# A change to a kernel

A Trainium2 kernel in raw Bass. Each change is traced through the code before it is run; then its result is given, and at the end why.

## The inputs

From the reference program:

~~~python
kernel_name = 'mk_adj_ffn_d1_adj_r2_5cd2df'
~~~

The reference program's inputs, by name, type and shape:

~~~text
x: float32 [8, 1024, 128]
adj: int32 [1024, 1024]
L0_gnn_Wq: float32 [128, 128]
L0_gnn_bq: float32 [128]
L0_gnn_Wk: float32 [128, 128]
L0_gnn_bk: float32 [128]
L0_gnn_Wv: float32 [128, 128]
L0_gnn_bv: float32 [128]
L0_gnn_Wo: float32 [128, 128]
L0_gnn_bo: float32 [128]
L0_gnn_gamma: float32 [128]
L0_gnn_beta: float32 [128]
L0_ffn_Wg: float32 [128, 8]
L0_ffn_bg: float32 [8]
L0_ffn_W1: float32 [8, 128, 256]
L0_ffn_b1: float32 [8, 256]
L0_ffn_W2: float32 [8, 256, 128]
L0_ffn_b2: float32 [8, 128]
~~~

## The kernel

This version passes the check below. Parts that the changes do not touch are left out, as marked.

~~~python
import collections
from contextlib import ExitStack
import numpy as np
import concourse.bass as bass
from concourse import mybir
F32 = mybir.dt.float32
BF16 = mybir.dt.bfloat16
I32 = mybir.dt.int32
U32 = mybir.dt.uint32
ALU = mybir.AluOpType
ACT = mybir.ActivationFunctionType
AXIS = mybir.AxisListType
P = 128
BATCH, SEQ, D = 8, 1024, 128
HEADS, DH = 4, 32
EXPERTS, HIDDEN = 8, 256
BLOCK = 512
TILES = BLOCK // P
TOKENS = BATCH * SEQ
BLOCKS = TOKENS // BLOCK
CHUNKS = SEQ // P
STEPS = BLOCKS * CHUNKS
SQUARES = BLOCK // DH
LN_EPS = 1e-5
SCORE_SCALE = 1.0 / float(np.sqrt(DH))
CLIP = 10.0 * float(np.sqrt(DH))
LAG = 2
E_RING = 3
PARTS = 12
PAIRS = [(a, b) for a in range(EXPERTS) for b in range(a + 1, EXPERTS)]
NP = len(PAIRS)
ROOM = TOKENS // P + 1
SPARE = NP * ROOM
ROW = 260
ID_AT = 2 * D
NOWHERE = 1 << 20
FFN_TILES = (TOKENS + NP * (P - 1)) // P
WAY_IN = HIDDEN + 2
WIDE = WAY_IN + HIDDEN
XT_RING, XN_RING, W_RING, H_RING, O_RING = 9, 3, 3, 3, 6
COPIED_ACT = 12
def sure(v):
    return (v + 1) * TILES - NP * (P - 1) // P
GROUPS = [(12, 0, sure(12)), (14, sure(12), sure(14)), (15, sure(14), FFN_TILES)]
REST = len(GROUPS) - 1
GROUP_OF = {at: g for g, (_, at, _) in enumerate(GROUPS)}
MASKED_AT = GROUPS[REST][1]
LONGEST = max(end - at for _, at, end in GROUPS)
SLOTS = FFN_TILES + 2
SPREAD = [0, 1, 4, 9, 15, 22, 32, 34]
SPAN = SPREAD[-1] + 1
LOWEST = -3.0e38
def code_of(a, b):
    return float(SPREAD[a] + SPREAD[b])
def need(eng, sem, value):
    if value > 0:
        eng.wait_ge(sem, value)
LATE = BLOCKS - 2
def is_block(u):
    return 0 <= u < BLOCKS
def done(u):
    return min(max(u + 1, 0), BLOCKS)
def graph_transformer_layer(nc, x, adjT, wqT, bq, wkT, bk, wvT, bv, woT, bo, gamma, beta,
                            wg, bg, w1, b1T, w2, b2, out):
    ctx = ExitStack()
    with ctx:
        def sb(name, shape, dt=F32):
            return ctx.enter_context(nc.sbuf_tensor(name, shape, dt))
        def sem(name):
            return ctx.enter_context(nc.semaphore(name))
        def sems(name, n):
            return [sem(f"{name}_{k}") for k in range(n)]
        def bank(name, shape):
            return ctx.enter_context(nc.psum_tensor(name, shape, F32))
        x_blocks = x.rearrange("b n d -> (b n) d").rearrange("(v t p) d -> v p t d", t=TILES, p=P)
        out_rows = out.rearrange("b n d -> (b n) d")
        sorted_tiles = nc.dram_tensor("sorted_rows", (SPARE + 1, P, ROW), F32).ap()
        sorted_rows = sorted_tiles.rearrange("a p d -> (a p) d")
        ident = sb("ident", [P, P])
        tri = sb("tri", [P, P], BF16)
        all_ones = sb("all_ones", [P, P], BF16)
# ... lines 82 to 91 left out
        W_Q, W_K, W_V, W_O = range(4)
# ... lines 93 to 105 left out
        b2_rep = sb("b2_rep", [P, EXPERTS, D])
        near = sb("near", [P, 6 * SEQ])
        near_u = near[:].bitcast(U32)
        x_in, xn = (near[:, k * SEQ:(k + 1) * SEQ].rearrange("p (a t d) -> p a t d", a=2, t=TILES) for k in (3, 4))
        xnT = near[:, 5 * SEQ:6 * SEQ].rearrange("p (a n) -> p a n", a=2)
        xnT_bo = sb("xnT_bo", [P, 4, BLOCK])
        q_last, k_last = sb("q_last", [P, BLOCK]), sb("k_last", [P, SEQ])
        v_last = sb("v_last", [P, CHUNKS, D])
        qT = [q_last[:], near[:, 0:BLOCK], near[:, BLOCK:2 * BLOCK]]
        kT = [near[:, SEQ:2 * SEQ], k_last[:]]
        v_sb = [near[:, 2 * SEQ:3 * SEQ].rearrange("p (c d) -> p c d", d=D), v_last[:]]
        e = sb("e", [P, E_RING, HEADS, BLOCK])
        ctx_part = sb("ctx_part", [P, PARTS, SQUARES, DH])
# ... lines 119 to 134 left out
        NG = len(GROUPS)
# ... lines 136 to 161 left out
        owner = sb("owner", [NP, NG, LONGEST])
        table = sb("table", [1, FFN_TILES, 4], I32)
        ln = {}
        both = {name: sb(f"ln13_{name}", [P, 2 * TILES, size])
                for name, size in (("mv", 3), ("minus", 1), ("var", 1), ("rstd", 1), ("shift", 1))}
        for n in ("1", "2", "3"):
            if n == "2":
                of = {name: sb(f"ln2_{name}", [P, TILES, size])
                      for name, size in (("mv", 3), ("minus", 1), ("var", 1), ("rstd", 1), ("shift", 1))}
            else:
                at = int(n) // 3 * TILES
                of = {name: both[name][:, at:at + TILES, :] for name in both}
            ln[n] = dict(stats=sb(f"ln{n}_stats", [P, TILES, 6]), **of,
                         s_stats=sem(f"ln{n}_stats_ready"), s_mv=sem(f"ln{n}_mv_ready"),
                         s_minus=sem(f"ln{n}_minus_ready"), s_var=sem(f"ln{n}_var_ready"),
                         s_rstd=sem(f"ln{n}_rstd_ready"), s_shift=sem(f"ln{n}_shift_ready"),
                         s_out=sem(f"ln{n}_out_ready"), name=n)
        scores_ps = bank("scores_ps", [P, HEADS, BLOCK])
        ctx_ps = bank("ctx_ps", [P, BLOCK])
        z_ps = bank("z_ps", [P, BLOCK])
        job_ps = [bank(f"job_ps{k}", [P, BLOCK]) for k in range(2)]
        def turned_x2_ps(v):
            return job_ps[1] if v < LATE - 2 else job_ps[0]
        def rank_ps(v):
            return job_ps[0] if v in (12, 14) else job_ps[1]
        def turned_ps(v):
            return job_ps[1] if v == 1 else job_ps[0]
        def k_ps(v):
            return job_ps[1] if v <= 1 else job_ps[0]
        def v_ps(v):
            return job_ps[1] if v == 1 else job_ps[0]
        def q_ps(v):
            return (ctx_ps, job_ps[1], job_ps[0])[min(v, 2)]
        table_ps = [job_ps[0]] + [job_ps[1]] * (len(GROUPS) - 1)
        twice_ps = table_ps[REST][:, 2 * P:2 * P + GROUPS[REST][2] - GROUPS[REST][1]]
        experts, part_flat = bound_mem[:, 0, :], bound_mem[:, 1, :]
        B2_SPAN = (EXPERTS - 1) * WIDE + D
        b2_pair = sb("b2_pair", [P, B2_SPAN])
        xt_at = [6 * SEQ + (k - XT_RING) * ROW for k in range(XT_RING)]
        e_flat = e[:].rearrange("p a b c -> p (a b c)")
        xT_at = [k * P for k in range(XN_RING)]
        hid_at = [xT_at[-1] + P + k * 4 * P for k in range(H_RING)]
        o_at = [hid_at[-1] + 4 * P + k * D for k in range(O_RING)]
        wc_at = [k * 2 * WAY_IN for k in range(W_RING)]
        x2b_at = [W_RING * 2 * WAY_IN + k * D for k in range(2)]
        x_loaded = sems("x_loaded", 2)
        post_loaded = sems("post_loaded", 2)
# ... lines 209 to 267 left out
        table_filled, table_ready = sem("table_filled"), sem("table_ready")
        xt_loaded = sems("xt_loaded", XT_RING)
        xt_filled = sem("xt_filled")
        xt_turned = sem("xt_turned")
        w_copied, w_copied_act = sem("w_copied"), sem("w_copied_act")
        hidden_pre = sem("hidden_pre")
        hidden_ready = sem("hidden_ready")
        y_ready = sem("y_ready")
        x2b_ready = sem("x2b_ready")
        o_ready = sem("o_ready")
        out_stored = sems("out_stored", XT_RING)
        both_minus, both_rstd = sem("both_minus_ready"), sem("both_rstd_ready")
        HALF0_D = CHUNKS // 2
        block = ctx.enter_context(nc.Block())
        @block.sync
        def _(sp):
            def row(ap, n, parts=P):
                return ap.rearrange("(a n) -> a n", a=1).to_broadcast([parts, n])
            def column(ap):
                return ap.rearrange("(p a) -> p a", a=1)
            def load_x(v):
                need(sp, ln["1"]["s_out"], v - 1)
                sp.dma_start(x_in[:, v % 2], x_blocks[v]).then_inc(x_loaded[v % 2], 16)
# ... lines 291 to 311 left out
            def load_post(v):
                need(sp, x2_ready, v - 1)
                sp.dma_start(x_post[:, v % 2], x_blocks[v]).then_inc(post_loaded[v % 2], 16)
# ... lines 315 to 332 left out
            sp.wait_ge(q_filled, BLOCKS)
            for i in range(FFN_TILES):
                if i in GROUP_OF:
                    g = GROUP_OF[i]
                    sp.wait_ge(table_ready, g + 1)
                    for k in range(3):
                        sp.wait_ge(scattered[k], 16 * TILES * len(range(k, GROUPS[g][0] + 1, 3)))
                if i == XT_RING:
                    load_post(BLOCKS - 1)
                at = sp.value_load(table[0:1, i, 0:1], min_val=0, max_val=SPARE * P)
                r = i % XT_RING
                need(sp, out_stored[r], 16 * (i // XT_RING))
                sp.dma_start(near[:, xt_at[r]:xt_at[r] + ROW], sorted_rows[bass.ds(at, P), :])\
                    .then_inc(xt_loaded[r], 16)
            for r in range(XT_RING):
                sp.wait_ge(out_stored[r], 16 * len(range(r, FFN_TILES, XT_RING)))
        @block.tensor
        def _(pe):
            def scores(s):
# ... lines 352 to 357 left out
                for h in range(HEADS):
                    rows_of = slice(DH * h, DH * (h + 1))
                    ins = pe.matmul(scores_ps[:, h, :], kT[u // 2 % 2][rows_of, j * P:(j + 1) * P],
                                    qT[u % 3][rows_of, :], start=True, stop=True)
                ins.then_inc(score_ready, 1)
            def context(s):
# ... lines 364 to 368 left out
                for h in range(HEADS):
                    rows_of = slice(DH * h, DH * (h + 1))
                    ins = pe.matmul(ctx_ps[rows_of, :], v_sb[u // 2 % 2][:, j, rows_of], e[:, s % E_RING, h, :],
                                    start=True, stop=True)
                ins.then_inc(ctx_ready, 1)
                if j == 0:
                    need(pe, z_turned, u)
                for h in range(HEADS):
                    rows_of = slice(DH * h, DH * (h + 1))
                    ins = pe.matmul(z_ps[rows_of, :], one_column[:, j, :], e[:, s % E_RING, h, :],
                                    start=j == 0, stop=j == CHUNKS - 1, skip_group_check=True)
                ins.then_inc(z_added, 1)
            def turn_xn(v):
                pe.wait_ge(ln["1"]["s_out"], v + 1)
                need(pe, one_hot_ready, done(v - 5))
                if v == 1:
                    pe.wait_ge(k_ready, 1)
                if v == 2:
                    pe.wait_ge(v_ready, 1)
                for t in range(TILES):
                    ins = pe.transpose(turned_ps(v)[:, t * P:(t + 1) * P], xn[:, v % 2, t, :], ident[:])
                ins.then_inc(xnT_filled, 1)
            def keys(v):
                if v == 0:
                    pe.wait_ge(xnT_ready, 1)
                    pe.wait_ge(bias_ready, 1)
                else:
                    pe.wait_ge(xnT_bo_ready, v + 1)
                pe.matmul(k_ps(v)[:], w_proj[:, W_K, :], xnT[:, v % 2, :], start=True, stop=True)\
                    .then_inc(k_filled, 1)
            def values(v):
                pe.wait_ge(k_ready, v + 1)
                if v == 0:
                    pe.wait_ge(xnT_bo_ready, 1)
                for t in range(TILES):
                    cols = slice(t * P, (t + 1) * P)
                    ins = pe.matmul(v_ps(v)[:, cols], xnT[:, v % 2, cols], w_proj[:, W_V, :], start=True, stop=True)
                ins.then_inc(v_filled, 1)
            def queries(v):
                need(pe, v_ready, v + 1 if v else 0)
                pe.matmul(q_ps(v)[:], w_proj[:, W_Q, :], xnT[:, v % 2, :], start=True, stop=True)\
                    .then_inc(q_filled, 1)
            def turn_xn2(v):
# ... lines 412 to 418 left out
                for t in range(TILES):
                    ins = pe.transpose(turned_x2_ps(v)[:, t * P:(t + 1) * P], x_rows[:, v % 3, t, 0:D], ident[:])
                ins.then_inc(xn2T_filled, 1)
            def gate(v):
                pe.wait_ge(xn2T_ready, v + 1)
                need(pe, q_ready, done(v + 4))
                if v == 0:
                    pe.wait_ge(gates_spread, 1)
                for t in range(TILES):
                    ins = pe.matmul(job_ps[0][:, t * SPAN:(t + 1) * SPAN], xn2T[:, t * P:(t + 1) * P], wg_sb[:],
                                    start=True, stop=True)
                ins.then_inc(gate_filled, 1)
            def rank(v):
                pe.wait_ge(one_hot_ready, v + 1)
                if v == 15:
                    pe.wait_ge(table_ready, 2)
                if rank_ps(v) is job_ps[1]:
                    need(pe, ln["2"]["s_out"], done(v if v == 13 else v + 1))
                to = rank_ps(v)[:, 0:(TILES + 1) * NP].rearrange("p (t n) -> p t n", n=NP)
                pe.matmul(to[:, 0:TILES, :], tri[:], one_hot[:], start=True, stop=False, skip_group_check=True)
                pe.matmul(to[:, TILES, :], all_ones[:], one_hot[:, TILES - 1, :], start=False, stop=False,
                          skip_group_check=True)
                for t in range(TILES - 1):
                    pe.matmul(to[:, t + 1:TILES + 1, :], all_ones[:],
                              one_hot[:, t:t + 1, :].to_broadcast([P, TILES - t, NP]),
                              start=False, stop=False, skip_group_check=True)
                if v == 0:
                    pe.wait_ge(ranks_begun, 1)
                before = first_rank[0:1] if v == 0 else totals[:, (v - 1) % 2]
                pe.matmul(to[:], one_row[:], before.to_broadcast([1, TILES + 1, NP]), start=False, stop=True,
                          skip_group_check=True).then_inc(rank_filled, 1)
            def project(v, tiles=range(TILES)):
                pe.wait_ge(ctxT_ready, v + 1)
                need(pe, ranks_ready, done(v - 1 if v == 14 else v - 2))
                if v <= LATE - 2:
                    need(pe, xn2T_ready, v)
                if v == 15:
                    pe.wait_ge(ln["2"]["s_out"], 15)
                pe.wait_ge(xnT_bo_ready, v + 1)
                for t in tiles:
                    cols = slice(t * P, (t + 1) * P)
                    pe.transpose(job_ps[1][:, cols], xnT_bo[:, v % 4, cols], ident[:])
                    ins = pe.matmul(job_ps[1][:, cols], ctxT[:, cols], w_proj[:, W_O, :], start=False, stop=True,
                                    skip_group_check=True)
                if TILES - 1 in tiles:
                    ins.then_inc(proj_filled, 1)
# ... lines 465 to 476 left out
                ins.then_inc(n_col_filled, 1)
            def ends(g):
                pe.wait_ge(t_col_ready, g + 1)
                pe.matmul(table_ps[g][0:NP, 8:9], tri_pairs[:], t_col[:, g:g + 1], start=True, stop=True)\
                    .then_inc(end_filled, 1)
            def lookup(g):
                n = GROUPS[g][2] - GROUPS[g][1]
                pe.wait_ge(owner_ready, g + 1)
                pe.wait_ge(row_of_ready, g + 1)
                to = table_ps[g][0:1, 16:16 + 4 * n].rearrange("a (k i) -> a k i", k=4)
                if g == REST:
                    pe.wait_ge(twice_own_ready, 1)
                    pe.matmul(twice_ps, all_ones[0:NP, :], twice_own[:, 0:n], start=True, stop=True)
                pe.matmul(to[:, 0, :], one_column[0:NP, 0, 0:1], row_of[:, g, 0:n], start=True, stop=True)
                for k in range(3):
                    ins = pe.matmul(to[:, 1 + k, :], offsets[:, k:k + 1], owner[:, g, 0:n], start=True, stop=True)
                ins.then_inc(table_filled, 1)
            def turn_tile(i):
                r = i % XT_RING
                pe.wait_ge(xt_loaded[r], 16 * (i // XT_RING + 1))
                need(pe, xt_turned, i - 1)
                if i == 0:
                    pe.wait_ge(clipped, STEPS)
                pe.transpose(scores_ps[:, 2 + i % 2, 0:P], near[:, xt_at[r]:xt_at[r] + D], ident[:])\
                    .then_inc(xt_filled, 1)
            def first_product(i):
                pe.wait_ge(xt_turned, i + 1)
                need(pe, hidden_ready, 4 * (i - 1))
                xT = e_flat[:, xT_at[i % XN_RING]:xT_at[i % XN_RING] + P]
                for k in range(4):
                    if k % 2 == 0:
                        if i < COPIED_ACT:
                            pe.wait_ge(w_copied_act, 2 * i + 1 + k // 2)
                        else:
                            pe.wait_ge(w_copied, 2 * (i - COPIED_ACT) + 1 + k // 2)
                    at = wc_at[i % W_RING] + k // 2 * WAY_IN + k % 2 * P
                    ins = pe.matmul(scores_ps[:, i % 2, k * P:(k + 1) * P], part_flat[:, at:at + P], xT,
                                    start=True, stop=True)
                ins.then_inc(hidden_pre, 1)
            ways_out = {}
            def load_ways_out(i):
                if i in GROUP_OF:
                    pe.wait_ge(table_ready, GROUP_OF[i] + 1)
                if i == 0:
                    pe.wait_ge(experts_loaded, 16 * 4)
                _, ways_out[i] = nc.values_load_multi_w_load_instructions(
                    table[0:1, i, 1:3], engines=(mybir.EngineType.PE,), min_val=0, max_val=(EXPERTS - 1) * WIDE,
                    skip_runtime_bounds_check_because="a tile has one pair or none, and these are its constants")
            def second_product(i):
                to = (ctx_ps, z_ps)[i % 2][:, 0:D]
                need(pe, o_ready, i - 1)
                if i == 0:
                    pe.wait_ge(ctx_turned, STEPS)
                if i == 1:
                    pe.wait_ge(z_turned, BLOCKS)
                for k in range(4):
                    pe.wait_ge(hidden_ready, 4 * i + k + 1)
                    h_at = hid_at[i % H_RING] + k * P
                    w_out = experts[:, WAY_IN + k % 2 * D:WAY_IN + k % 2 * D + (EXPERTS - 1) * WIDE + D]
                    ins = pe.matmul(to, e_flat[:, h_at:h_at + P], w_out[:, bass.ds(ways_out[i][k // 2], D)],
                                    start=k == 0, stop=k == 3)
                ins.then_inc(y_ready, 1)
            pe.wait_ge(ident_ready, 1)
            pe.wait_ge(proj_loaded, 16 * 8)
            pe.matmul(job_ps[1][:, 0:1], w_proj[:, W_O, :], bv_sb[:], start=True, stop=True).then_inc(bias_filled, 1)
            turn_xn(0)
            keys(0)
            queries(0)
            for u in range(BLOCKS):
                for j in range(CHUNKS):
                    s = u * CHUNKS + j
# ... lines 548 to 597 left out
            for k in range(SLOTS):
                if k < FFN_TILES:
                    turn_tile(k)
                if k < LAG:
# ... lines 602 to 606 left out
                if k == 12:
                    project(15)
                if k == 13:
                    rank(14)
                if k == 16:
                    columns(1)
                if k == 18:
                    ends(1)
                if k == 20:
                    turn_xn2(15)
                if k == 21:
                    lookup(1)
                if k == 23:
                    rank(15)
                if k == 24:
                    columns(2)
                if k == 26:
                    ends(2)
                if k == 29:
                    lookup(2)
                if k >= 2:
                    load_ways_out(k - 2)
                if 1 <= k <= FFN_TILES:
                    first_product(k - 1)
                if k == 2:
                    rank(13)
                if k == 11:
                    gate(14)
                if k == 21:
                    gate(15)
                if k >= 2:
                    second_product(k - 2)
                if k == 2:
                    project(14)
        @block.scalar
        def _(act):
            def exponentials(s):
                act.wait_ge(clipped, s + 1)
                every = e[:, s % E_RING]
                nc.scalar.activation(every, every, ACT.Exp, scale=SCORE_SCALE).then_inc(exp_done, 1)
            def normalise(l, v, dst, src):
                act.wait_ge(l["s_shift"], v + 1)
                for t in range(TILES):
                    ins = nc.scalar.activation(dst[:, t, :], src[:, t, :], ACT.Identity, bias=l["shift"][:, t, :],
                                               scale=l["rstd"][:, t, :])
                ins.then_inc(l["s_out"], 1)
            def normalise_x(v):
                need(act, xnT_filled, v - 1)
                normalise(ln["1"], v, xn[:, v % 2], x_in[:, v % 2])
            def normalise_proj(v):
                need(act, x2_ready, v)
                normalise(ln["2"], v, n2, job_ps[1][:].rearrange("p (t d) -> p t d", d=D))
            def normalise_x2(v):
                normalise(ln["3"], v, x_rows[:, v % 3, :, 0:D], x_rows[:, v % 3, :, D:2 * D])
            def drain_xnT(v):
                act.wait_ge(xnT_filled, v + 1)
                nc.scalar.activation(xnT[:, v % 2, :], turned_ps(v)[:], ACT.Copy).then_inc(xnT_ready, 1)
                need(act, proj_filled, done(v - 4))
                if v == 0:
                    act.wait_ge(bias_ready, 1)
                nc.scalar.activation(xnT_bo[:, v % 4, :], turned_ps(v)[:], ACT.Identity, bias=bo_all[:, 0:1])\
                    .then_inc(xnT_bo_ready, 1)
            def drain_k(v):
                act.wait_ge(k_filled, v + 1)
                need(act, clipped, CHUNKS * 2 * (v // 2 - 1))
                nc.scalar.activation(kT[v // 2 % 2][:, v % 2 * BLOCK:(v % 2 + 1) * BLOCK], k_ps(v)[:], ACT.Identity,
                                     bias=bk_sb[:, 0:1]).then_inc(k_ready, 1)
            def drain_v(v):
                act.wait_ge(v_filled, v + 1)
                need(act, ctx_ready, CHUNKS * 2 * (v // 2 - 1))
                nc.scalar.activation(v_sb[v // 2 % 2][:, v % 2 * TILES:(v % 2 + 1) * TILES, :],
                                     v_ps(v)[:].rearrange("p (t d) -> p t d", d=D), ACT.Copy).then_inc(v_ready, 1)
            def drain_q(v):
                act.wait_ge(q_filled, v + 1)
                need(act, clipped, CHUNKS * (v - 2))
                nc.scalar.activation(qT[v % 3], q_ps(v)[:], ACT.Identity, bias=bq_sb[:, 0:1])\
                    .then_inc(q_ready, 1)
            def drain_xn2T(v):
                act.wait_ge(xn2T_filled, v + 1)
                need(act, gate_filled, v)
                nc.scalar.activation(xn2T[:], turned_x2_ps(v)[:], ACT.Copy).then_inc(xn2T_ready, 1)
            def drain_turned(i):
                act.wait_ge(xt_filled, i + 1)
                need(act, hidden_pre, i - XN_RING + 1)
                at = xT_at[i % XN_RING]
                nc.scalar.activation(e_flat[:, at:at + P], scores_ps[:, 2 + i % 2, 0:P], ACT.Copy)\
                    .then_inc(xt_turned, 1)
            ways_in = {}
            def load_ways_in(i):
                if i in GROUP_OF:
                    act.wait_ge(table_ready, GROUP_OF[i] + 1)
                _, ways_in[i] = nc.values_load_multi_w_load_instructions(
                    table[0:1, i, 1:3], engines=(mybir.EngineType.Activation,), min_val=0,
                    max_val=(EXPERTS - 1) * WIDE,
                    skip_runtime_bounds_check_because="a tile has one pair or none, and these are its constants")
            def copy_weights(i):
                if i == 0:
                    act.wait_ge(clipped, STEPS)
                    act.wait_ge(experts_loaded, 16 * 4)
                need(act, y_ready, i - W_RING + 1)
                for k in range(2):
                    at = wc_at[i % W_RING] + k * WAY_IN
                    nc.scalar.activation(part_flat[:, at:at + WAY_IN], experts[:, bass.ds(ways_in[i][k], WAY_IN)],
                                         ACT.Copy).then_inc(w_copied_act, 1)
            def gelus(i):
                need(act, y_ready, i - H_RING + 1)
                act.wait_ge(hidden_pre, i + 1)
                for k in range(4):
                    bias_at = wc_at[i % W_RING] + k // 2 * WAY_IN + HIDDEN + k % 2
                    h_at = hid_at[i % H_RING] + k * P
                    nc.scalar.activation(e_flat[:, h_at:h_at + P], scores_ps[:, i % 2, k * P:(k + 1) * P], ACT.Gelu,
                                         bias=part_flat[:, bias_at:bias_at + 1]).then_inc(hidden_ready, 1)
            act.wait_ge(half_ready, 1)
            nc.scalar.activation(minus_one[:], minus_half[:], ACT.Copy, scale=2.0).then_inc(one_ready, 1)
            act.wait_ge(proj_loaded, 16 * 8)
            act.wait_ge(ident_ready, 1)
            normalise_x(0)
            drain_xnT(0)
            drain_k(0)
            drain_q(0)
            normalise_x(1)
            drain_v(0)
            for u in range(BLOCKS):
                for j in range(CHUNKS):
                    s = u * CHUNKS + j
                    exponentials(s)
                    if u == 0:
                        if j == 1:
                            drain_xnT(1)
                            normalise_x(2)
                        if j == 2:
# ... lines 738 to 767 left out
            for k in range(SLOTS):
                if k == 0:
                    act.wait_ge(z_added, STEPS - 1)
                if k == E_RING - 1:
                    act.wait_ge(z_added, STEPS)
                if k < FFN_TILES:
                    drain_turned(k)
                if k < COPIED_ACT:
                    load_ways_in(k)
                    copy_weights(k)
                if k == 5:
                    normalise_proj(14)
                if k == 9:
                    normalise_x2(14)
                if k == 11:
                    drain_xn2T(14)
                if k == 15:
                    normalise_proj(15)
                if k == 19:
                    normalise_x2(15)
                if k == 21:
                    drain_xn2T(15)
                if 1 <= k <= FFN_TILES:
                    gelus(k - 1)
        @block.vector
        def _(dve):
            def begin_statistics(l, v, src):
                need(dve, l["s_out"], v)
                for t in range(TILES):
                    ins = dve.bn_stats(l["stats"][:, t, :], src[:, t, :])
                ins.then_inc(l["s_stats"], 1)
            def end_statistics(l, v):
                dve.wait_ge(l["s_stats"], v + 1)
                for t in range(TILES):
                    ins = dve.bn_aggr(l["mv"][:, t, 0:2], l["stats"][:, t, :])
                ins.then_inc(l["s_mv"], 1)
                dve.wait_ge(l["s_mv"], v + 1)
                if v == 0:
                    dve.wait_ge(ident_ready, 1)
                dve.tensor_reduce(l["var"][:, :, 0], l["mv"][:, :, 1:3], AXIS.X, ALU.add).then_inc(l["s_var"], 1)
            def statistics(l, v, src):
                begin_statistics(l, v, src)
                end_statistics(l, v)
            def prepare_bound(half, c):
                dve.wait_ge(adj_loaded[2 * half + c // 4], 16)
                dve.tensor_scalar(bound[:, half, c, :], bound_i[:, half, c, :], 0.0, 2 * CLIP, ALU.not_equal, ALU.mult)\
                    .then_inc(bound_raw_d, 1)
                dve.wait_ge(bound_raw_d, c + 1)
                dve.tensor_scalar(bound[:, half, c, :], bound[:, half, c, :], CLIP, None, ALU.subtract)\
                    .then_inc(bound_d, 1)
            def clip(s):
# ... lines 819 to 823 left out
                need(dve, z_added, s - E_RING + 1)
                to = bound[:, u % 2, j:j + 1, :].to_broadcast([P, HEADS, BLOCK])
                dve.wait_ge(score_ready, s + 1)
                dve.scalar_tensor_tensor(out=e[:, s % E_RING], in0=scores_ps[:], scalar=-CLIP, in1=to,
                                         op0=ALU.max, op1=ALU.min).then_inc(clipped, 1)
            def turn(s):
                dve.wait_ge(ctx_ready, s + 1)
                u, j = divmod(s - PARTS, CHUNKS)
                if u >= 0:
                    need(dve, ctx_added, (CHUNKS - 1) * u + max(j, 1))
                dve.transpose(ctx_part[:, s % PARTS, :, :].rearrange("p a b -> p (a b)"), ctx_ps[:])\
                    .then_inc(ctx_turned, 1)
            def invert_sums(v):
                dve.wait_ge(z_added, CHUNKS * (v + 1))
                dve.transpose(z_part[:].rearrange("p a b -> p (a b)"), z_ps[:]).then_inc(z_turned, 1)
                dve.wait_ge(z_turned, v + 1)
                need(dve, ctx_scaled, CHUNKS // 2 * (v - 1))
                dve.reciprocal(z_inv[:, v % 2].rearrange("p k s a -> p s (k a)"), z_part[:, :, 0:CHUNKS])\
                    .then_inc(z_inverted, 1)
            def scale_last(j):
                at = (CHUNKS * (BLOCKS - 1) + j) % PARTS
                pair = ctx_part[:, at:at + 2]
                dve.wait_ge(z_inverted, BLOCKS)
                dve.wait_ge(ctx_turned, STEPS)
                dve.tensor_tensor(pair, pair, z_inv[:, (BLOCKS - 1) % 2, j:j + 2].to_broadcast([P, 2, SQUARES, DH]),
                                  ALU.mult).then_inc(last_scaled, 1)
            def add_last(j):
                v = BLOCKS - 1
                to, at = ctx_sum[:, v % 2], (CHUNKS * v + j) % PARTS
                dve.wait_ge(last_scaled, j // 2 + 1)
                if j == 1:
                    need(dve, ctxT_ready, v - 1)
                    first = ctx_part[:, at - 1]
                else:
                    dve.wait_ge(ctx_added, (CHUNKS - 1) * v + j - 1)
                    first = to
                dve.tensor_tensor(to, first, ctx_part[:, at], ALU.add).then_inc(ctx_added, 1)
            def turn_sum(v):
                dve.wait_ge(ctx_added, (CHUNKS - 1) * (v + 1))
                need(dve, proj_filled, v)
                dve.transpose(ctxT[:], ctx_sum[:, v % 2].rearrange("p a b -> p (a b)")).then_inc(ctxT_ready, 1)
# ... lines 865 to 895 left out
            def sum_biases(a):
                if a == 0:
                    dve.wait_ge(rows_loaded, 16 * 5)
                at, n = PAIRS.index((a, a + 1)), EXPERTS - 1 - a
                dve.tensor_tensor(b2_pair[:, at * D:(at + n) * D].rearrange("p (n d) -> p n d", d=D),
                                  b2_rep[:, a + 1:EXPERTS, :], b2_rep[:, a:a + 1, :].to_broadcast([P, n, D]),
                                  ALU.add).then_inc(b2_paired, 1)
            def count_rows(g):
                v = GROUPS[g][0]
                last = totals[:, v % 2, 0, :]
                dve.wait_ge(ranks_ready, v + 1)
                dve.tensor_tensor(n_row[:, g, :], last, first_rank[0:1, 0, :], ALU.subtract).then_inc(n_row_ready, 1)
# ... lines 908 to 938 left out
            def find_rows(g):
                one, n = slice(g, g + 1), GROUPS[g][2] - GROUPS[g][1]
                dve.wait_ge(owner_ready, g + 1)
                if g == REST:
                    dve.tensor_scalar(ahead_col[:], from_col[:, one], back_col[:, one], None, ALU.subtract)\
                        .then_inc(ahead_ready, 1)
                dve.tensor_scalar(row_in[:, g, 0:n], edge[:, 1, 0:n], from_col[:, one], back_col[:, one],
                                  ALU.add, ALU.min).then_inc(row_in_ready, 1)
                if g == REST:
                    dve.wait_ge(ahead_ready, 1)
                    dve.tensor_scalar(twice[:, 0:n], edge[:, 1, 0:n], ahead_col[:], 0.0, ALU.add, ALU.max)\
                        .then_inc(twice_ready, 1)
                dve.wait_ge(row_in_ready, g + 1)
                dve.scalar_tensor_tensor(out=row_of[:, g, 0:n], in0=row_in[:, g, 0:n], scalar=home[:],
                                         in1=owner[:, g, 0:n], op0=ALU.add, op1=ALU.mult).then_inc(row_of_ready, 1)
                if g == REST:
                    dve.wait_ge(twice_ready, 1)
                    dve.tensor_tensor(twice_own[:, 0:n], twice[:, 0:n], owner[:, g, 0:n], ALU.mult)\
                        .then_inc(twice_own_ready, 1)
                if g < REST:
                    dve.tensor_scalar(left_col[:, one], begin_col[:, one], -1.0, float(n), ALU.mult, ALU.add)\
                        .then_inc(left_ready, 1)
                    dve.wait_ge(left_ready, g + 1)
                    dve.scalar_tensor_tensor(out=fit_col[:, one], in0=left_col[:, one], scalar=0.0, in1=t_col[:, one],
                                             op0=ALU.max, op1=ALU.min).then_inc(fit_ready, 1)
                    dve.wait_ge(fit_ready, g + 1)
                    dve.tensor_tensor(done_col[:, g + 1:g + 2], done_col[:, one], fit_col[:, one], ALU.add)\
                        .then_inc(done_ready, 1)
            def write_table(g):
                at, end = GROUPS[g][1:]
                n = end - at
                dve.wait_ge(table_filled, g + 1)
                of = table_ps[g][0:1, 16:16 + 4 * n].rearrange("a (k i) -> a k i", k=4)
                dve.tensor_scalar(table[:, at:end, 0], of[:, 0, :], float(SPARE * P), None, ALU.add)
                if g == REST:
                    dve.tensor_scalar(mask[:, 0:n], twice_ps, row_number[:], float(NOWHERE), ALU.is_gt, ALU.mult)\
                        .then_inc(mask_ready, 1)
                dve.tensor_copy(table[:, at:end, 1:4].rearrange("a i k -> a k i"), of[:, 1:4, :])\
                    .then_inc(table_ready, 1)
            offsets_of = {}
            def load_offsets(i):
                if i in GROUP_OF:
                    dve.wait_ge(table_ready, GROUP_OF[i] + 1)
                first = 1 if i >= COPIED_ACT else 3
                _, loaded = nc.values_load_multi_w_load_instructions(
                    table[0:1, i, first:4], engines=(mybir.EngineType.DVE,), min_val=0, max_val=(EXPERTS - 1) * WIDE,
                    skip_runtime_bounds_check_because="a tile has one pair or none, and these are its constants")
                offsets_of[i] = [None] * (first - 1) + list(loaded)
            def copy_weights(i):
                need(dve, y_ready, i - W_RING + 1)
                for k in range(2):
                    at = wc_at[i % W_RING] + k * WAY_IN
                    dve.tensor_copy(part_flat[:, at:at + WAY_IN], experts[:, bass.ds(offsets_of[i][k], WAY_IN)])\
                        .then_inc(w_copied, 1)
            def add_bias(i):
                x2_at, at = xt_at[i % XT_RING] + D, x2b_at[i % 2]
                dve.wait_ge(xt_filled, i + 1)
                need(dve, o_ready, i - 1)
                if i == 0:
                    dve.wait_ge(b2_paired, EXPERTS - 1)
                dve.tensor_tensor(part_flat[:, at:at + D], near[:, x2_at:x2_at + D],
                                  b2_pair[:, bass.ds(offsets_of[i][2], D)], ALU.add).then_inc(x2b_ready, 1)
            def finish(i):
                dve.wait_ge(y_ready, i + 1)
                dve.wait_ge(x2b_ready, i + 1)
                if i >= O_RING:
                    dve.wait_ge(out_stored[(i - O_RING) % XT_RING], 16 * ((i - O_RING) // XT_RING + 1))
                at = o_at[i % O_RING]
                dve.tensor_tensor(e_flat[:, at:at + D], (ctx_ps, z_ps)[i % 2][:, 0:D],
                                  part_flat[:, x2b_at[i % 2]:x2b_at[i % 2] + D], ALU.add).then_inc(o_ready, 1)
            def statistics_x(v):
                dve.wait_ge(x_loaded[v % 2], 16 * (v // 2 + 1))
                statistics(ln["1"], v, x_in[:, v % 2])
            statistics_x(0)
            dve.wait_ge(bias_filled, 1)
            dve.scalar_tensor_tensor(out=bo_all[:], in0=job_ps[1][:, 0:1], scalar=float(CHUNKS), in1=bo_sb[:],
                                     op0=ALU.mult, op1=ALU.add).then_inc(bias_ready, 1)
            statistics_x(1)
            for c in range(HALF0_D):
                prepare_bound(0, c)
            for u in range(BLOCKS):
                for j in range(CHUNKS):
                    s = u * CHUNKS + j
                    clip(s)
                    if s >= LAG:
                        turn(s - LAG)
                    if s == 0:
                        statistics_x(2)
                    if u == 0 and j >= HALF0_D:
# ... lines 1028 to 1064 left out
            for k in range(SLOTS):
                if COPIED_ACT <= k < FFN_TILES:
                    copy_weights(k)
                if k == 1:
                    turn(STEPS - 2)
                    choose(13)
                if k == 2:
                    turn(STEPS - 1)
                    invert_sums(15)
                if k + 1 < FFN_TILES:
                    load_offsets(k + 1)
                if k == 2:
                    turn_sum(14)
                    place(13)
                if k == 3:
                    dve.wait_ge(proj_filled, 15)
                    statistics(ln["2"], 14, proj_rows)
                if k in (4, 5, 6):
                    scale_last(2 * k - 8)
                if k == 7:
                    dve.wait_ge(x2_ready, 15)
                    statistics(ln["3"], 14, x_rows[:, 14 % 3, :, D:2 * D])
                if k == 8:
                    scale_last(6)
                if k == 13:
                    dve.wait_ge(proj_filled, 16)
                    statistics(ln["2"], 15, proj_rows)
                if k >= 2:
                    add_bias(k - 2)
                if 5 <= k <= 9:
                    add_last(k - 4)
                if k == 9:
                    add_last(6)
                if k == 10:
                    add_last(7)
                    turn_sum(15)
                if k == 11:
                    choose(14)
                if k == 14:
                    place(14)
                    count_rows(1)
                if k == 16:
                    count_tiles(1)
                if k == 16:
                    dve.wait_ge(x2_ready, 16)
                    statistics(ln["3"], 15, x_rows[:, 15 % 3, :, D:2 * D])
                if k == 18:
                    find_owners(1)
                if k == 19:
                    find_rows(1)
                if k == 21:
                    write_table(1)
                    choose(15)
                if k == 23:
                    place(15)
                    count_rows(2)
                if k == 24:
                    count_tiles(2)
                if k == 26:
                    find_owners(2)
                if k == 27:
                    find_rows(2)
                if k == 29:
                    write_table(2)
                if k >= 2:
                    finish(k - 2)
        @block.gpsimd
        def _(pool):
            nc.gpsimd.memset(minus_half[:], -0.5).then_inc(half_ready, 1)
            nc.gpsimd.memset(ident[:], 0.0)
            for n in ("1", "2", "3"):
                nc.gpsimd.memset(ln[n]["mv"][:, :, 2:3], LN_EPS)
            nc.gpsimd.memset(one_row[:], 1.0)
            nc.gpsimd.memset(one_column[:], 0.0)
            nc.gpsimd.memset(tri[:], 1.0)
            nc.gpsimd.memset(tri_pairs[:], 1.0)
            nc.gpsimd.memset(pad_row[:], 0.0)
            nc.gpsimd.memset(wg_sb[:], 0.0)
            nc.gpsimd.memset(bg_row[:], LOWEST)
            nc.gpsimd.memset(x_rows[:, :, :, ID_AT:ROW], 0.0)
            nc.gpsimd.memset(done_col[:, 0:1], 0.0).then_inc(pool_cleared, 1)
            pool.wait_ge(pool_cleared, 1)
            nc.gpsimd.affine_select(out=ident[:], in_=ident[:], compare_op=ALU.not_equal, fill=1.0, base=0,
                                    pattern=[[-1, P]], channel_multiplier=1).then_inc(ident_ready, 1)
            def pool_consts():
                for k in range(CHUNKS):
# ... lines 1151 to 1178 left out
            def prepare_bound(half, c):
                n = c - HALF0_D if half == 0 else HALF0_D + c
                pool.wait_ge(adj_loaded[2 * half + c // 4], 16)
                nc.gpsimd.tensor_scalar(bound[:, half, c, :], bound_i[:, half, c, :], 0.0, -2 * CLIP, ALU.is_equal, ALU.mult)\
                    .then_inc(bound_raw_p, 1)
                pool.wait_ge(bound_raw_p, n + 1)
                nc.gpsimd.tensor_scalar(bound[:, half, c, :], bound[:, half, c, :], CLIP, None, ALU.add)\
                    .then_inc(bound_p, 1)
# ... lines 1187 to 1212 left out
            def scatter(v, tiles=range(TILES)):
                pool.wait_ge(slot_ready, v + 1)
                pool.wait_ge(ln["3"]["s_out"], v + 1)
                pool.wait_ge(id_ready, v + 1)
                for t in tiles:
                    nc.gpsimd.indirect_dma_start(
                        out=sorted_rows, out_offset=bass.IndirectOffsetOnAxis(ap=slot[:, v % 2, t:t + 1], axis=0),
                        in_=x_rows[:, v % 3, t, :], in_offset=None).then_inc(scattered[v % 3], 16)
# ... lines 1221 to 1231 left out
            def add_beta(v):
                pool.wait_ge(post_loaded[v % 2], 16 * (v // 2 + 1))
                nc.gpsimd.tensor_tensor(x_post[:, v % 2], x_post[:, v % 2], beta_row, ALU.add).then_inc(beta_added, 1)
            def scale(v, j):
                if j == 0:
                    pool.wait_ge(z_inverted, v + 1)
                    pool.wait_ge(ctx_turned, CHUNKS * (v + 1))
                at = (CHUNKS * v + j) % PARTS
                pair = ctx_part[:, at:at + 2]
                nc.gpsimd.tensor_tensor(pair, pair, z_inv[:, v % 2, j:j + 2].to_broadcast([P, 2, SQUARES, DH]),
                                        ALU.mult).then_inc(ctx_scaled, 1)
            def add_context(v, j):
                to, at = ctx_sum[:, v % 2], (CHUNKS * v + j) % PARTS
                pool.wait_ge(ctx_scaled, CHUNKS // 2 * v + j // 2 + 1)
                if j == 1:
                    need(pool, ctxT_ready, v - 1)
                    first = ctx_part[:, at - 1]
                else:
                    pool.wait_ge(ctx_added, (CHUNKS - 1) * v + j - 1)
                    first = to
                nc.gpsimd.tensor_tensor(to, first, ctx_part[:, at], ALU.add).then_inc(ctx_added, 1)
            def mask_id(i):
                r, of = i % XT_RING, i - MASKED_AT
                if of == 0:
                    pool.wait_ge(mask_ready, 1)
                pool.wait_ge(xt_loaded[r], 16 * (i // XT_RING + 1))
                id_u = near_u[:, xt_at[r] + ID_AT:xt_at[r] + ID_AT + 1]
                nc.gpsimd.tensor_tensor(id_u, id_u, mask[:, of:of + 1], ALU.add).then_inc(id_masked, 1)
            def store(i):
                pool.wait_ge(o_ready, i + 1)
                need(pool, id_masked, i - MASKED_AT + 1)
                r = i % XT_RING
                at, id_at = o_at[i % O_RING], xt_at[r] + ID_AT
                nc.gpsimd.indirect_dma_start(
                    out=out_rows, out_offset=bass.IndirectOffsetOnAxis(ap=near_u[:, id_at:id_at + 1], axis=0),
                    in_=e_flat[:, at:at + D], in_offset=None, bounds_check=TOKENS - 1, oob_is_err=False)\
                    .then_inc(out_stored[r], 16)
            root(ln["1"], 0)
# ... lines 1270 to 1322 left out
            for k in range(SLOTS):
                if k in (2, 3, 8, 9):
                    scatter(13, (k - 2 if k < 4 else k - 6,))
                if k == 3:
                    root(ln["2"], 14)
                if k == 4:
                    add_residual(14)
                if k == 7:
                    root(ln["3"], 14)
                if k == 9:
                    add_beta(15)
                if k == 13:
                    root(ln["2"], 15)
                if k == 15:
                    add_residual(15)
                if k == 16:
                    root(ln["3"], 15)
                if 17 <= k <= 20:
                    scatter(14, (k - 17,))
                if 24 <= k <= 27:
                    scatter(15, (k - 24,))
                if MASKED_AT <= k - 1 < FFN_TILES:
                    mask_id(k - 1)
                if k >= 2:
                    store(k - 2)
def kernel(x, adj, L0_gnn_Wq, L0_gnn_bq, L0_gnn_Wk, L0_gnn_bk, L0_gnn_Wv, L0_gnn_bv, L0_gnn_Wo, L0_gnn_bo,
           L0_gnn_gamma, L0_gnn_beta, L0_ffn_Wg, L0_ffn_bg, L0_ffn_W1, L0_ffn_b1, L0_ffn_W2, L0_ffn_b2):
    import concourse.bacc as bacc
    from concourse.bass_utils import run_bass_kernel_spmd
    laid = dict(x=x, adjT=np.asarray(adj).T, wqT=np.asarray(L0_gnn_Wq).T, bq=L0_gnn_bq,
                wkT=np.asarray(L0_gnn_Wk).T, bk=L0_gnn_bk, wvT=np.asarray(L0_gnn_Wv).T, bv=L0_gnn_bv,
                woT=np.asarray(L0_gnn_Wo).T, bo=L0_gnn_bo, gamma=L0_gnn_gamma, beta=L0_gnn_beta,
                wg=L0_ffn_Wg, bg=L0_ffn_bg, w1=L0_ffn_W1,
                b1T=np.asarray(L0_ffn_b1).reshape(EXPERTS * 2, P).T, w2=L0_ffn_W2, b2=L0_ffn_b2)
    nc = bacc.Bacc("TRN2", target_bir_lowering=False, num_devices=1)
    arrays, args = {}, []
    for name, value in laid.items():
        a = np.ascontiguousarray(value)
        arrays[f"in_{name}"] = a
        args.append(nc.dram_tensor(f"in_{name}", a.shape, mybir.dt.from_np(a.dtype), kind="ExternalInput").ap())
    out = nc.dram_tensor("out", (BATCH, SEQ, D), F32, kind="ExternalOutput").ap()
    graph_transformer_layer(nc, *args, out)
    results = run_bass_kernel_spmd(nc, [arrays], core_ids=[0])
    return results.results[0]["out"]
~~~

## The check

Each version is built for the chip and then run in the instruction-level simulator with its race detector on. The run must end, and the outputs must be finite and agree with the reference within bounds. A version can fail by a data race, a semaphore race, a deadlock, NaN or inf, wrong values, a read of memory that it has not written, or a refusal by the build. The simulator fills memory that was never written with NaN and refuses most reads of bytes that still belong to an earlier tile.

## Change 1, to the kernel above

~~~diff
--- before.py
+++ after.py
@@ -37,7 +37,9 @@
 FFN_TILES = (TOKENS + NP * (P - 1)) // P
 WAY_IN = HIDDEN + 2
 WIDE = WAY_IN + HIDDEN
-XT_RING, XN_RING, W_RING, H_RING, O_RING = 9, 3, 3, 3, 6
+XT_RING, XN_RING, W_RING, H_RING, O_RING = 9, 4, 5, 4, 6
+FIRST, SECOND = 2, 4
+TURNED_RING, HIDDEN_RING, Y_RING = 4, 3, 4
 COPIED_ACT = 12
 def sure(v):
     return (v + 1) * TILES - NP * (P - 1) // P
@@ -46,7 +48,7 @@
 GROUP_OF = {at: g for g, (_, at, _) in enumerate(GROUPS)}
 MASKED_AT = GROUPS[REST][1]
 LONGEST = max(end - at for _, at, end in GROUPS)
-SLOTS = FFN_TILES + 2
+SLOTS = FFN_TILES + SECOND
 SPREAD = [0, 1, 4, 9, 15, 22, 32, 34]
 SPAN = SPREAD[-1] + 1
 LOWEST = -3.0e38
@@ -182,6 +184,13 @@
         job_ps = [bank(f"job_ps{k}", [P, BLOCK]) for k in range(2)]
         def turned_x2_ps(v):
             return job_ps[1] if v < LATE - 2 else job_ps[0]
+        def turned_tile_ps(i):
+            return scores_ps[:, HIDDEN_RING, i % TURNED_RING * P:(i % TURNED_RING + 1) * P]
+        def hidden_ps(i, k):
+            return scores_ps[:, i % HIDDEN_RING, k * P:(k + 1) * P]
+        def y_ps(i):
+            at = i % Y_RING // 2 * D
+            return (ctx_ps, z_ps)[i % 2][:, at:at + D]
         def rank_ps(v):
             return job_ps[0] if v in (12, 14) else job_ps[1]
         def turned_ps(v):
@@ -494,14 +503,14 @@
             def turn_tile(i):
                 r = i % XT_RING
                 pe.wait_ge(xt_loaded[r], 16 * (i // XT_RING + 1))
-                need(pe, xt_turned, i - 1)
+                need(pe, xt_turned, i - TURNED_RING + 1)
                 if i == 0:
                     pe.wait_ge(clipped, STEPS)
-                pe.transpose(scores_ps[:, 2 + i % 2, 0:P], near[:, xt_at[r]:xt_at[r] + D], ident[:])\
+                pe.transpose(turned_tile_ps(i), near[:, xt_at[r]:xt_at[r] + D], ident[:])\
                     .then_inc(xt_filled, 1)
             def first_product(i):
                 pe.wait_ge(xt_turned, i + 1)
-                need(pe, hidden_ready, 4 * (i - 1))
+                need(pe, hidden_ready, 4 * (i - HIDDEN_RING + 1))
                 xT = e_flat[:, xT_at[i % XN_RING]:xT_at[i % XN_RING] + P]
                 for k in range(4):
                     if k % 2 == 0:
@@ -510,7 +519,7 @@
                         else:
                             pe.wait_ge(w_copied, 2 * (i - COPIED_ACT) + 1 + k // 2)
                     at = wc_at[i % W_RING] + k // 2 * WAY_IN + k % 2 * P
-                    ins = pe.matmul(scores_ps[:, i % 2, k * P:(k + 1) * P], part_flat[:, at:at + P], xT,
+                    ins = pe.matmul(hidden_ps(i, k), part_flat[:, at:at + P], xT,
                                     start=True, stop=True)
                 ins.then_inc(hidden_pre, 1)
             ways_out = {}
@@ -523,8 +532,8 @@
                     table[0:1, i, 1:3], engines=(mybir.EngineType.PE,), min_val=0, max_val=(EXPERTS - 1) * WIDE,
                     skip_runtime_bounds_check_because="a tile has one pair or none, and these are its constants")
             def second_product(i):
-                to = (ctx_ps, z_ps)[i % 2][:, 0:D]
-                need(pe, o_ready, i - 1)
+                to = y_ps(i)
+                need(pe, o_ready, i - Y_RING + 1)
                 if i == 0:
                     pe.wait_ge(ctx_turned, STEPS)
                 if i == 1:
@@ -624,18 +633,18 @@
                     ends(2)
                 if k == 29:
                     lookup(2)
-                if k >= 2:
-                    load_ways_out(k - 2)
-                if 1 <= k <= FFN_TILES:
-                    first_product(k - 1)
+                if k >= SECOND:
+                    load_ways_out(k - SECOND)
+                if 0 <= k - FIRST < FFN_TILES:
+                    first_product(k - FIRST)
                 if k == 2:
                     rank(13)
                 if k == 11:
                     gate(14)
                 if k == 21:
                     gate(15)
-                if k >= 2:
-                    second_product(k - 2)
+                if k >= SECOND:
+                    second_product(k - SECOND)
                 if k == 2:
                     project(14)
         @block.scalar
@@ -689,7 +698,7 @@
                 act.wait_ge(xt_filled, i + 1)
                 need(act, hidden_pre, i - XN_RING + 1)
                 at = xT_at[i % XN_RING]
-                nc.scalar.activation(e_flat[:, at:at + P], scores_ps[:, 2 + i % 2, 0:P], ACT.Copy)\
+                nc.scalar.activation(e_flat[:, at:at + P], turned_tile_ps(i), ACT.Copy)\
                     .then_inc(xt_turned, 1)
             ways_in = {}
             def load_ways_in(i):
@@ -714,7 +723,7 @@
                 for k in range(4):
                     bias_at = wc_at[i % W_RING] + k // 2 * WAY_IN + HIDDEN + k % 2
                     h_at = hid_at[i % H_RING] + k * P
-                    nc.scalar.activation(e_flat[:, h_at:h_at + P], scores_ps[:, i % 2, k * P:(k + 1) * P], ACT.Gelu,
+                    nc.scalar.activation(e_flat[:, h_at:h_at + P], hidden_ps(i, k), ACT.Gelu,
                                          bias=part_flat[:, bias_at:bias_at + 1]).then_inc(hidden_ready, 1)
             act.wait_ge(half_ready, 1)
             nc.scalar.activation(minus_one[:], minus_half[:], ACT.Copy, scale=2.0).then_inc(one_ready, 1)
@@ -787,8 +796,8 @@
                     normalise_x2(15)
                 if k == 21:
                     drain_xn2T(15)
-                if 1 <= k <= FFN_TILES:
-                    gelus(k - 1)
+                if 0 <= k - FIRST < FFN_TILES:
+                    gelus(k - FIRST)
         @block.vector
         def _(dve):
             def begin_statistics(l, v, src):
@@ -1004,7 +1013,7 @@
                 if i >= O_RING:
                     dve.wait_ge(out_stored[(i - O_RING) % XT_RING], 16 * ((i - O_RING) // XT_RING + 1))
                 at = o_at[i % O_RING]
-                dve.tensor_tensor(e_flat[:, at:at + D], (ctx_ps, z_ps)[i % 2][:, 0:D],
+                dve.tensor_tensor(e_flat[:, at:at + D], y_ps(i),
                                   part_flat[:, x2b_at[i % 2]:x2b_at[i % 2] + D], ALU.add).then_inc(o_ready, 1)
             def statistics_x(v):
                 dve.wait_ge(x_loaded[v % 2], 16 * (v // 2 + 1))
@@ -1089,8 +1098,8 @@
                 if k == 13:
                     dve.wait_ge(proj_filled, 16)
                     statistics(ln["2"], 15, proj_rows)
-                if k >= 2:
-                    add_bias(k - 2)
+                if k >= SECOND:
+                    add_bias(k - SECOND)
                 if 5 <= k <= 9:
                     add_last(k - 4)
                 if k == 9:
@@ -1126,8 +1135,8 @@
                     find_rows(2)
                 if k == 29:
                     write_table(2)
-                if k >= 2:
-                    finish(k - 2)
+                if k >= SECOND:
+                    finish(k - SECOND)
         @block.gpsimd
         def _(pool):
             nc.gpsimd.memset(minus_half[:], -0.5).then_inc(half_ready, 1)
@@ -1343,8 +1352,8 @@
                     scatter(15, (k - 24,))
                 if MASKED_AT <= k - 1 < FFN_TILES:
                     mask_id(k - 1)
-                if k >= 2:
-                    store(k - 2)
+                if k >= SECOND:
+                    store(k - SECOND)
 def kernel(x, adj, L0_gnn_Wq, L0_gnn_bq, L0_gnn_Wk, L0_gnn_bk, L0_gnn_Wv, L0_gnn_bv, L0_gnn_Wo, L0_gnn_bo,
            L0_gnn_gamma, L0_gnn_beta, L0_ffn_Wg, L0_ffn_bg, L0_ffn_W1, L0_ffn_b1, L0_ffn_W2, L0_ffn_b2):
     import concourse.bacc as bacc
~~~

### Trace

1. Diff hunks, in order.
- Constants: XN_RING 3→4, W_RING 3→5, H_RING 3→4. New are FIRST=2, SECOND=4, TURNED_RING=4, HIDDEN_RING=3 and Y_RING=4. The `xT_at`, `hid_at`, `o_at`, `wc_at` and `x2b_at` offsets move.
- SLOTS becomes FFN_TILES+4.
- PSUM helpers: turned tiles go to four column quarters of `scores_ps` bank 3, hidden to banks 0..2, and y to two column ranges each of `ctx_ps` and `z_ps`.
- PE: `turn_tile`, `first_product` and `second_product` get new targets and looser `need` values on `xt_turned`, `hidden_ready` and `o_ready`. Slot positions become k-2 and k-4.
- ACT: `drain_turned` and `gelus` read through the helpers; gelus run at k-2.
- DVE: `finish` reads `y_ps(i)`; `add_bias` and `finish` run at k-4.
- Pool: `store` runs at k-4.

2. Sizes. NP=28 and FFN_TILES=(8192+3556)//128=91. GROUPS are (12,0,25), (14,25,33) and (15,33,91), and SLOTS=95. In `e_flat` (6144 columns) xT takes 0..511, hid starts at 512, 1024, 1536 and 2048 and ends at 2560, and o ends at 3328. In `part_flat` the weights take 5*516=2580 columns and x2b ends at 2836. The experts view next to it needs 8*514=4112 columns of the same `bound_mem` row length, so this fits.

3. Does the larger ring reach a part of `e` that attention still reads? Step 126 uses e slot 0 (columns 0..2047) and step 127 uses slot 1 (2048..4095). ACT waits `z_added` ≥ 127 at k=0, which frees slot 0 for xT and for hid 0..2. `hid_at[3]`=2048 is first written by gelus(3) at k=5, after `act.wait_ge(z_added, STEPS)` at k=2. o is written after `y_ready`, which PE raises behind its context work. Closed.

4. SBUF ring reuse.
- `drain_turned(i)` waits `hidden_pre` ≥ i-3, so first_product(i-4) has read that xT.
- `copy_weights(i)` waits `y_ready` ≥ i-4, so second_product(i-5) is done. It had waited for gelus(i-5), so the bias columns are free too.
- `gelus(i)` waits `y_ready` ≥ i-3, which is the second_product(i-4) that read the same hid slot.
- x2b keeps two slots with `o_ready` ≥ i-1, enough for its reader finish(i-2).
At i=12 weight slot 2 passes from ACT's tile 7 to DVE; `y_ready` ≥ 8 covers it. These hold.

5. Can the deeper schedule deadlock? At PE slot k, turn_tile(k) needs drain(k-4), first_product(k-2) needs drain(k-2), and second_product(k-4) needs gelus(k-4) from ACT slot k-2. At ACT slot k, drain(k) needs the transpose at the start of PE slot k, copy_weights(k) needs second_product(k-5) from PE slot k-1, and gelus(k-2) needs first_product(k-2) of PE slot k. None points forward. PE's project(15) at 12 needs DVE's turn_sum(15) at 10, ahead of finish(6). Pool scatters batch 14 at slots 17..20, before tile 25 is wanted at 25. Load i needs store(i-9), at pool slot i-5. At the end, k=94 handles tile 90 in second_product, finish and store, and k=92 handles it in first_product and gelus. The SP tail waits for all stores. No cycle appears among the printed lines.

6. Masks and offsets. mask_id(33) runs at pool slot 34 and store(33) at 37, with `id_masked` ≥ 1. `offsets_of[i]` is loaded at slot i-1 and its last register is read at i+4. That is only a few more live registers, and nothing printed limits them. Table readiness at DVE slots 21 and 29 precedes tile 25 at 24 and tile 33 at 32.

7. Hidden banks. first_product(i) uses bank i%3 and waits `hidden_ready` ≥ 4(i-2), so every gelu of tile i-3 has read it. gelus(i-1) and gelus(i-2) read the other two banks. Bank 3 is not touched by these. This keeps one writer or reader per bank.

8. Turned tiles in bank 3: can PE write a quarter while ACT reads another? The old target was `scores_ps[:, 2 + i % 2, 0:P]` with `need(pe, xt_turned, i - 1)`: tile i had its own bank and waited for tile i-2's drain, while drain(i-1) read the other bank. Now every tile is in bank 3 and the wait is `i - TURNED_RING + 1`. For i=1 the need is -2, so there is no wait. drain_turned(0) reads bank 3 columns 0..127 on partitions 0..127, while turn_tile(1) writes columns 128..255 of the same bank and partitions. The only waits of turn_tile(1) are `xt_loaded[1]` and PE order. For i=10, `xt_turned` ≥ 7 orders drain(6) only; drains 7, 8 and 9 are free to overlap the transpose.

9. Could other waits in PE's queue order it? Before turn_tile(10), first_product(7) waits `xt_turned` ≥ 8 and second_product(5) waits for gelus(5). Neither covers drain(9) or drain(8). ACT waits for `xt_filled` ≥ i+1 and `hidden_pre` ≥ i-3, so it may read tile 9 while PE writes tile 10. At the start this is also likely in time: ACT's k=0 is held by `act.wait_ge(z_added, STEPS - 1)`, then drains tile 0, while PE moves on from its slot 0 work to turn_tile(1). The k<LAG lines are partly left out and are not relied on for the steady-state case.

10. Disjoint columns do not excuse this. The Trainium skill's PSUM page says that a TensorE write and a ScalarE access to one bank and 32-partition quadrant at once raise a collision even at different columns, and that guarding must be by bank × quadrant. The column ring is sound by address only.

11. y has the same shape. y_ps(0) is `ctx_ps` columns 0..127 and y_ps(2) is `ctx_ps` columns 128..255. second_product(2) has `need(pe, o_ready, -1)`, no wait, while finish(0) on DVE reads `ctx_ps`. Its `hidden_ready` waits come from ACT, whose copy and gelu waits ask for no `o_ready`. For i=10, `o_ready` ≥ 7 covers finish(6), while finish(8) reads the same bank unordered. Before, `o_ready` ≥ i-1 covered finish(i-2), the bank's last reader.

12. Does `start=True` in a shared bank lose a sum? It clears bits, not data, and PE finishes each group of four before the next, so finished y values stay. No wrong sum comes from this.

13. Weighing. SBUF rings, slot order, tails and space hold. Two unordered same-bank pairs remain: PE transpose against ACT drain in `scores_ps` bank 3, met first, and PE second product against DVE finish in `ctx_ps`/`z_ps`. The forecast is a data race reported as a PSUM bank conflict. The remaining doubt is whether the detector judges PSUM by bank or by bytes.

Verdict before the run: it fails with a data race (chance of passing: 27 in 100).

### Result

The version failed with a data race.

~~~text
PsumBankConflict: PSUM bank conflict (core 0): Activation READ(scores_ps) and the earlier PE WRITE(scores_ps) both use PSUM bank 3, partitions 0-31, and nothing orders them: the earlier instruction is PE instruction #2002 and engine Activation is only synchronized with PE instructions through #1997.
Prior Instruction I-4191 :  PE Matmult wait:S[xt_loaded_1]>=16 out=[dt.float32@scores_ps_set+1664:[[2048, 128], [1, 128]]] in=[dt.float32@ident_set:[[128, 128], [1, 128]], dt.float32@near_set+4064:[[6144, 128], [1, 128]]] start_tensor_calc=True stop_tensor_calc=True is_transpose=True tile_size=(128, 128) tile_position=(0, 0)  update:S[xt_filled]++1
Current Instruction I-9494 : ACT Activation wait:S[xt_filled]>=1 out=[dt.float32@e_set:[[6144, 128], [1, 128]]] in=[dt.float32@scores_ps_set+1536:[[2048, 128], [1, 128]], 0, 1, 0] func=ActivationFunctionType.Copy  update:S[xt_turned]++1
~~~

## Trying a fix

Step 8 found this: offset 1664 is `turn_tile(1)` writing bank 3, offset 1536 is `drain_turned(0)` reading it; Activation's synchronization stops at #1997, before PE #2002. Step 11 found the same slip in `second_product`. Both PE waits must count the bank's last reader.

~~~diff
--- before.py
+++ after.py
@@ -504,5 +504,5 @@
                 r = i % XT_RING
                 pe.wait_ge(xt_loaded[r], 16 * (i // XT_RING + 1))
-                need(pe, xt_turned, i - TURNED_RING + 1)
+                need(pe, xt_turned, i)
                 if i == 0:
                     pe.wait_ge(clipped, STEPS)
@@ -534,5 +534,5 @@
             def second_product(i):
                 to = y_ps(i)
-                need(pe, o_ready, i - Y_RING + 1)
+                need(pe, o_ready, i - 1)
                 if i == 0:
                     pe.wait_ge(ctx_turned, STEPS)
~~~

Transpose i now follows drain i-1, the last reader of bank 3; product i follows finish i-2, the last reader of its y bank. PE slot k then needs ACT's drain at slot k-1 and DVE's finish at slot k-2, so no printed wait points forward. The deeper SBUF rings, three hidden banks and slot schedule stay. The risk left is a left-out wait that relied on the old slot order, which the first stop may have hidden. Chance of passing: 86 in 100.

The patched version passed the check.

The pass confirms that both waits together satisfy the check; neither was tried alone, and no chip ran the patched version. It cures the fault, since each PE write now follows the last read of its bank. Given up is the overlap of transpose i with drain i-1, which the old two banks allowed; the column quarters add no depth. Splitting `turned_tile_ps` over two banks would regain it, at the cost of the third hidden bank.

## Why change 1 failed

The Trainium skill's PSUM page decides it: two engines are kept apart per bank and 32-partition quadrant, whatever the columns. Before the change, turned tiles alternated between two banks and `need(pe, xt_turned, i - 1)` covered a bank's last drain; `need(pe, o_ready, i - 1)` did the same for y.

A chip would be harmed if the accesses overlapped: the skill describes an error status and wrong data for colliding readers.

The trace in hindsight. Steps 8 to 10 decided it.

Step 8 is false in one item: "drains 7, 8 and 9 are free to overlap the transpose". Drain 7 is ordered, because `first_product(7)` in PE slot 9 waits for `xt_turned` >= 8. Step 9 has the right count, leaving drains 8 and 9. Step 1 is false in one item: the `xT_at` and `wc_at` offsets only gain entries, while those of `hid_at`, `o_at` and `x2b_at` move.

The result settles step 13's doubt: the detector judges by bank. Step 11's second fault follows from the code but was never reported by a run; the patched version closes it with `need(pe, o_ready, i - 1)`.

Step 2's fit of the experts view rested on the left-out `bound_mem`, and step 6's room for registers on no limit being printed. The patched version keeps both and passed.

To carry over. When a PSUM ring is deepened by packing several tiles into columns of one bank, check that the writer's wait covers the other engine's last access to the whole bank and quadrant, since a wait sized to the column slot leaves the neighbouring columns' reader unordered.
